# A change to a kernel

A Trainium2 kernel in raw Bass. Each change is traced through the code before it is run; then its result is given, and at the end why.

## The inputs

The reference program's inputs, by name, type and shape:

~~~text
x: float32 [2, 512, 128]
ctx_1024: float32 [2, 77, 128]
mask_1x1xSxS2_if1: int32 [1, 1, 512, 77]
mask_Bx1xSxS2_ik1: int32 [2, 1, 512, 77]
mask_BxS2_bk0: bool [2, 77]
L0_attn_ln_gamma: float32 [128]
L0_attn_ln_beta: float32 [128]
L0_attn_W_qkv: float32 [128, 384]
L0_attn_b_qkv: float32 [384]
L0_attn_W_proj: float32 [128, 128]
L0_attn_b_proj: float32 [128]
L0_xattn_conv_w: float32 [4, 128, 128]
L0_xattn_conv_b: float32 [128]
L0_ffn_keys: float32 [16, 128]
L0_ffn_w1: float32 [16, 512, 128]
L0_ffn_b1: float32 [16, 512]
L0_ffn_w2: float32 [16, 128, 512]
L0_ffn_b2: float32 [16, 128]
L0_ffn_rw: float32 [16, 128]
L0_ffn_rb: float32 [16]
L1_attn_gamma: float32 [128]
L1_attn_Wq: float32 [128, 1024]
L1_attn_Wkv: float32 [128, 2048]
L1_attn_W_bilinear: float32 [16, 64, 64]
L1_attn_Wo: float32 [1024, 128]
L1_xattn_Wq: float32 [128, 128]
L1_xattn_bq: float32 [128]
L1_xattn_Wk: float32 [128, 128]
L1_xattn_bk: float32 [128]
L1_xattn_Wv: float32 [128, 128]
L1_xattn_bv: float32 [128]
L1_xattn_Wo: float32 [128, 128]
L1_xattn_bo: float32 [128]
L1_ffn_packed_weight: int32 [4096]
L1_ffn_weight_scale: float32 [1]
L1_ffn_bias: float32 [128]
L2_attn_qw: float32 [128, 128]
L2_attn_kw: float32 [128, 128]
L2_attn_vw: float32 [128, 128]
L2_attn_ow: float32 [128, 128]
L2_xattn_Wq: float32 [128, 128]
L2_xattn_Wk: float32 [128, 128]
L2_xattn_Wv: float32 [128, 128]
L2_xattn_Wo: float32 [128, 128]
L2_xattn_bo: float32 [128]
L2_ffn_router_w: float32 [4, 128, 4]
L2_ffn_router_b: float32 [4, 4]
L2_ffn_ln_g: float32 [4, 4, 128]
L2_ffn_ln_b: float32 [4, 4, 128]
L2_ffn_w1: float32 [4, 4, 128, 512]
L2_ffn_b1: float32 [4, 4, 512]
L2_ffn_w2: float32 [4, 4, 512, 128]
L2_ffn_b2: float32 [4, 4, 128]
L3_attn_w_qkv: float32 [128, 384]
L3_attn_b_qkv: float32 [384]
L3_attn_w_fc: float32 [128, 128]
L3_attn_b_fc: float32 [128]
L3_xattn_Wq: float32 [128, 128]
L3_xattn_bq: float32 [128]
L3_xattn_Wk: float32 [128, 128]
L3_xattn_bk: float32 [128]
L3_xattn_Wv: float32 [128, 128]
L3_xattn_bv: float32 [128]
L3_xattn_Wo: float32 [128, 128]
L3_xattn_bo: float32 [128]
L3_ffn_Wg: float32 [16, 128]
L3_ffn_W1: float32 [16, 128, 128]
L3_ffn_W2: float32 [16, 64, 128]
L3_ffn_Ws1: float32 [128, 256]
L3_ffn_Ws2: float32 [128, 128]
~~~

## The kernel

This version passes the check below. Parts that the changes do not touch are left out, as marked.

~~~python
from contextlib import ExitStack
import concourse.bass as bass
from concourse import mybir
import numpy as np
F32 = mybir.dt.float32
F32R = mybir.dt.float32r
BF16 = mybir.dt.bfloat16
I32 = mybir.dt.int32
U8 = mybir.dt.uint8
ACT = mybir.ActivationFunctionType
ALU = mybir.AluOpType
X_AXIS = mybir.AxisListType.X
P = 128
B, S, D = 2, 512, 128
T = B * S
NT = T // P
QT = S // P
SC = 77
H, DH = 16, 8
WH = 64
HF = 512
# ... lines 22 to 49 left out
    at, out = 0, {}
# ... lines 51 to 61 left out
def shape_constants():
    k = np.zeros((P, K_N), np.float32)
    def put(name, a):
        at, n = K_AT[name]
        k[:, at:at + n] = a
    put("ident", np.eye(P))
    rot = np.zeros((P, P))
# ... lines 69 to 85 left out
    put("l1_cos", np.tile(np.cos(emb), (2, 1)))
    put("l1_sin", np.tile(np.sin(emb), (2, 1)))
# ... lines 88 to 100 left out
    def up(self, n=1):
        self.total += n
        return self.sem, n
    def at(self, n):
        return self.sem, self.base + n
class Signals:
# ... lines 107 to 112 left out
    def settle(self):
        for s in self.by_name.values():
            s.base = s.total
def build(nc, x_in, ctx_in, mask1_in, mask2_in, mask3_in, packed_in, const_in, weights_in, weights1_in, weights3_in, cols_in,
# ... lines 117 to 120 left out
    signals = Signals(nc)
    bank = ctx.enter_context(nc.psum_tensor("bank", [P, 8, HF], F32))
# ... lines 123 to 127 left out
    def K(name):
        at, n = K_AT[name]
        return consts[:, at:at + n]
    def W(name, a=0, b=None):
        table, tile = (W_AT, weights) if name in W_AT else (W1_AT if name in W1_AT else W3_AT, weights13)
        at, n = table[name]
        return tile[:, at + a:at + (n if b is None else b)]
    def C(name, i=0):
        at, _ = C_AT[name]
        return cols[:, at + i:at + i + 1]
    def R(name, a=0, b=None):
        at, n = R_AT[name]
        return rows[:, at + a:at + (n if b is None else b)]
    ident = K("ident")
    x_tok = sb("x_tok", [P, NT, D])
    x_feat = sb("x_feat", [P, T])
    hat_feat = sb("hat_feat", [P, T])
# ... lines 145 to 147 left out
    rstd = sb("rstd", [P, NT])
    ctx_tok = sb("ctx_tok", [P, B, D])
    ctx_feat = sb("ctx_feat", [P, B * SC])
    identb = sb("identb", [P, P], BF16)
    causal_s = sb("causal_s", [P, P], BF16)
    causal_st = sb("causal_st", [P, P], BF16)
    ones32 = sb("ones32", [P, 32])
    q_feat = sb("q_feat", [P, T])
# ... lines 156 to 170 stand in the diff
    max_wide = sb("max_wide", [P, QT, P])
    o_feat = sb("o_feat", [P, HF])
    o_sums = sb("o_sums", [P, HF])
    o_tok = sb("o_tok", [P, B, QT, P])
    rsum = sb("rsum", [P, QT, 4])
    att_feat = sb("att_feat", [P, 8, T])
    NW = 4
    wring = probs[:, :, :, :].rearrange("p a b n -> p (a b n)").rearrange("p (w n) -> p w n", w=NW)
# ... lines 179 to 184 stand in the diff
    scratch = flat[:, 2 * T:2 * T + 7 * HF]
    x_keep = att_feat[:, 7, :].rearrange("p (t d) -> p t d", d=D)
    zeros = o_sums
    lg = sb("lg", [P, NT, 24])
    lg_rep = sb("lg_rep", [P, NT, 24])
    top8 = sb("top8", [P, NT, 8])
    top_in = sb("top_in", [P, NT, 8])
    picked = sb("picked", [P, NT, 16])
    small = sb("small", [P, NT, 4])
    loads = {n: nc.alloc_semaphore(n) for n in ("ld_const", "ld_x", "ld_w", "ld_w1", "ld_w3", "ld_ctx")}
    expert_loaded = [nc.alloc_semaphore(f"expert_loaded{i}") for i in range(NW)]
    expert_total = [0]
    done_q = signals("dve_step")
    def steps(eng, sig):
        def step(ins):
# ... lines 200 to 205 stand in the diff
        def _(sp):
            sp.dma_start(consts[:, :], const_in).then_inc(loads["ld_const"], 16)
            sp.dma_start(x_tok[:, :, :], x_in.rearrange("b (t p) d -> p (b t) d", p=P)).then_inc(loads["ld_x"], 16)
            sp.dma_start(cols[:, :], cols_in).then_inc(loads["ld_const"], 16)
            sp.dma_start(rows[:, :], rows_in.partition_broadcast(P)).then_inc(loads["ld_const"], 16)
            sp.dma_start(ctx_tok[0:SC, :, :], ctx_in.rearrange("b s d -> s b d")).then_inc(loads["ld_ctx"], 16)
            sp.dma_start(weights[:, :], weights_in).then_inc(loads["ld_w"], 16)
            sp.dma_start(weights13[:, 0:W1_N], weights1_in).then_inc(loads["ld_w1"], 16)
        @block.gpsimd
        def _(pool):
            pool.memset(KS[:, :, :, :].bitcast(F32), 0.0).then_inc(*init_done.up())
            pool.memset(QM[:, :, :].bitcast(F32), 0.0)
            pool.memset(v_aug[:, :, :, :], 0.0).then_inc(*init_done.up())
            pool.memset(max_wide[:, :, :], 0.0)
            pool.memset(ones32[:, :], 1.0)
            pool.memset(gate_parts[:, :].bitcast(F32), 0.0)
            pool.memset(zeros[:, :], 0.0).then_inc(*init_done.up())
            pool.wait_ge(*init_done.at(3))
            pool.memset(v_aug[:, :, :, DH:DH + 1], 1.0)
        @block.vector
        def _(dve):
            dve.wait_ge(loads["ld_const"], 48)
            dve.tensor_copy(identb[:, :], ident)
# ... lines 229 to 240 stand in the diff
            pe.wait_ge(loads["ld_x"], 16)
            for hf in range(2):
                for q in range(QT):
                    ins = pe.transpose(bank[:, hf, q * P:(q + 1) * P], x_tok[:, hf * QT + q, :], ident)
                ins.then_inc(*t_done.up())
            pe.wait_ge(loads["ld_ctx"], 16)
            for b in range(B):
# ... lines 248 to 250 left out
        def _(act):
            for hf in range(2):
                act.wait_ge(*t_done.at(hf + 1))
                act.copy(x_feat[:, hf * HF:(hf + 1) * HF], bank[:, hf, :])
            act.wait_ge(*t_done.at(3))
            act.copy(ctx_feat[:, :], bank[:, 2, 0:B * SC])
    signals.settle()
    def weights_here(pe):
        pe.wait_ge(loads["ld_w"], 16)
        for name in layer_loads:
            pe.wait_ge(loads[name], 16)
    layer_loads = []
    def norm_stage(terms=None, bias=None, residual_scale=None, norm=True, target="x", affine=None, store=False,
# ... lines 264 to 266 left out
        step_sig = signals("dve_step")
# ... lines 268 to 270 left out
        with nc.Block() as block:
            if terms is not None:
                @block.gpsimd
                def _(pool):
                    if bias is not None:
                        for hf in range(2):
                            half = slice(hf * QT, (hf + 1) * QT)
                            pool.tensor_tensor(res_tok[:, half, :], x_tok[:, half, :],
                                               bias.unsqueeze(1).broadcast_to([P, QT, D]), ALU.add
                                               ).then_inc(*res_done.up())
# ... lines 281 to 355 left out
            if store:
                @block.sync
                def _(sp):
                    view = out.rearrange("b (t p) d -> p (b t) d", p=P)
                    for hf in range(2):
                        sp.wait_ge(*tok_done.at(hf + 1))
                        half = slice(hf * QT, (hf + 1) * QT)
                        sp.dma_start(view[:, half, :], x_tok[:, half, :]).then_inc(*stored.up(16))
                    sp.wait_ge(*stored.at(32))
        signals.settle()
    def project_stage(source, wq, wk, wv, bq, bk, bv, cos=None, sin=None, bilinear=None, wide=False):
        proj, proj_used, raw, v_done, rotated, rot_used = (
            signals(n) for n in ("proj", "proj_used", "raw", "v_done", "rotated", "rot_used"))
        final, hi_done, bil_in = signals("final"), signals("hi_done"), signals("bil_in")
        step_sig = signals("dve_step")
        rotary = cos is not None
        ready = {}
        items = [(n, hf) for n in range(2) for hf in range(2)]
        feats = (q_feat, k_feat)
        with nc.Block() as block:
            @block.tensor
            def _(pe):
# ... lines 378 to 386 left out
                if rotary:
                    for i, (n, hf) in enumerate(items):
                        pe.wait_ge(*raw.at(i + 1))
# ... lines 390 to 399 left out
            def _(act):
                for i, (n, hf) in enumerate(items):
# ... lines 402 to 408 left out
                    ins.then_inc(*raw.up())
# ... lines 410 to 418 left out
                else:
                    for i, (n, hf) in enumerate(items):
                        act.wait_ge(*(rot_used if rotary else raw).at(i + 1))
                        hi = parts[("q_hi", "k_hi")[n]]
                        act.copy(hi[:, hf * HF:(hf + 1) * HF], feats[n][:, hf * HF:(hf + 1) * HF]
                                 ).then_inc(*hi_done.up())
            @block.vector
            def _(dve):
# ... lines 427 to 441 left out
                if rotary:
                    for i, (n, hf) in enumerate(items):
# ... lines 444 to 448 left out
                        dve.tensor_tensor(f, f, tmp, ALU.add).then_inc(*rot_used.up())
                if not wide:
                    for i, (n, hf) in enumerate(items):
                        dve.wait_ge(*hi_done.at(i + 1))
                        sl = slice(hf * HF, (hf + 1) * HF)
                        dve.tensor_tensor(parts[("q_lo", "k_lo")[n]][:, sl], feats[n][:, sl],
                                          parts[("q_hi", "k_hi")[n]][:, sl].bitcast(F32), ALU.subtract)
            if wide:
                @block.gpsimd
                def _(pool):
# ... lines 459 to 464 stand in the diff
        units = [(b, 0) for b in range(B)] if wide else [(b, g) for g in range(4) for b in range(B)]
        NU = len(units)
        MX_BANKS = [0, 1] if wide else [0, 1, 2]
        ST_BANKS = [2, 3] if wide else [3, 4, 5]
        NX, NS = len(MX_BANKS), len(ST_BANKS)
        NG = QT * NJ
        PVB, MISC, SUMS, SUMT = 6, 7, 5, 4
        LEAD = 1 if wide else 3
# ... lines 473 to 484 left out
        step_sig = signals("dve_step")
# ... lines 486 to 496 left out
        with nc.Block() as block:
            if not wide:
                @block.sync
                def _(sp):
                    for g in range(4):
                        if g >= NB_:
                            sp.wait_ge(*built.at(3 * B * (g - NB_ + 1)))
                            sp.wait_ge(*first_built.at(2 * B * (g - NB_ + 1)))
# ... lines 505 to 510 left out
                def _(pool):
                    for u, (b, g) in enumerate(units):
# ... lines 513 to 515 left out
                        if u >= 2:
                            pool.wait_ge(*st_done.at((u - 1) * NG))
                        for j in range(1, 4):
                            pool.tensor_scalar(KS[0:96, s, j, :], k_base(g)[0:96, tok], K("stack")[0:96, j:j + 1],
                                               None, ALU.mult).then_inc(*built.up())
            @block.tensor
            def _(pe):
                def max_step(u, i):
# ... lines 524 to 530 left out
                    if n >= NX:
                        pe.wait_ge(*mx_used.at(n - NX + 1))
# ... lines 533 to 539 left out
                    ins.then_inc(*mx_done.up())
# ... lines 541 to 546 left out
                def turn_maxima(u):
                    pe.wait_ge(*mp_done.at(u + 1))
# ... lines 549 to 555 left out
                    ins.then_inc(*mt_done.up())
                def scores(u, n):
                    kt, j = divmod(n, NJ)
                    m = u * NG + n
                    if n == 0:
                        pe.wait_ge(*m_ready.at(u + 1))
                    if m >= NS:
                        pe.wait_ge(*exp_done.at(m - NS + 1))
                    lo = kt * P if causal else 0
# ... lines 565 to 570 left out
                    ins.then_inc(*st_done.up())
                def values(u, kt):
                    b, g = units[u]
                    pe.wait_ge(*exp_done.at(u * NG + (kt + 1) * NJ))
                    if kt == 0 and u >= 1:
                        pe.wait_ge(*o_ready.at(u))
                    lo = kt * P if causal else 0
# ... lines 578 to 590 left out
                    ins.then_inc(*pv_done.up())
                def turn_result(u):
                    pe.wait_ge(*o_ready.at(u + 1))
                    if u + 1 < NU:
                        pe.wait_ge(*m_ready.at(u + 2))
# ... lines 596 to 630 left out
            def _(dve):
                step = steps(dve, step_sig)
                def reduce_step(u, i):
# ... lines 634 to 636 left out
                    dve.wait_ge(*mx_done.at(n + 1))
                    if wide:
                        o = max_wide[:, q, (64, 0)[j]:(64, 0)[j] + 1]
                        if i == 0 and u >= 1:
                            dve.wait_ge(*mt_done.at(u))
# ... lines 642 to 644 left out
                    ins.then_inc(*mx_used.up())
                    return ins
                def split_maxima(u):
                    if wide:
                        dve.wait_ge(*mx_used.at((u + 1) * NJ * QT))
                        dve.sem_inc(*mp_done.up())
                        return
                    dve.wait_ge(*mx_used.at((u + 1) * NJ * QT))
                    if u >= 1:
                        dve.wait_ge(*mt_done.at(u))
                    step(dve.tensor_copy(max_parts[:, :, 0:4], neg_max[:, :, :]))
                    dve.tensor_tensor(max_parts[:, :, 4:8], neg_max[:, :, :], max_parts[:, :, 0:4].bitcast(F32),
                                      ALU.subtract).then_inc(*mp_done.up())
                def normalise(u):
# ... lines 659 to 693 left out
            def _(act):
                def maxima_rows(u):
                    act.wait_ge(*mt_done.at(u + 1))
                    if wide:
                        act.copy(wide_q[64:65, u, 0, :], bank[64:65, MISC, :])
                        act.copy(wide_q[0:1, u, 1, :], bank[0:1, MISC, :]).then_inc(*m_ready.up())
                    else:
                        act.copy(QM[96:104, u % 2, :], bank[0:8, MISC, :]).then_inc(*m_ready.up())
                def build_first(u):
# ... lines 703 to 705 left out
                    if u >= 2:
                        act.wait_ge(*st_done.at((u - 1) * NG))
                    act.copy(QM[0:96, s, :], q_base(g)[0:96, tok]).then_inc(*first_built.up())
                    act.activation(KS[0:96, s, 0, :], k_base(g)[0:96, tok], ACT.Copy, scale=K("stack")[0:96, 0:1]
                                   ).then_inc(*first_built.up())
                def exponentials(u, n):
                    kt, j = divmod(n, NJ)
                    m = u * NG + n
                    act.wait_ge(*st_done.at(m + 1))
                    if j == 0 and u * QT + kt >= 2:
                        act.wait_ge(*pv_done.at(u * QT + kt - 1))
                    lo = kt * P if causal else 0
                    act.activation(probs[:, kt % 2, j, lo:S], bank[:, ST_BANKS[m % NS], lo:S], ACT.Exp, scale=scale).then_inc(*exp_done.up())
                def copy_result(u):
                    act.wait_ge(*pv_done.at((u + 1) * QT))
                    if u >= 1:
                        act.wait_ge(*ot_done.at(u))
                    if wide:
                        act.copy(o_sums[0:64, :], bank[0:64, SUMS, :])
                    act.copy(o_feat[:, :], bank[:, PVB, :]).then_inc(*o_ready.up())
                def flush_copy(u, k):
                    b = units[u][0]
                    act.wait_ge(*fl_done.at(k))
                    act.copy(att_feat[:, chunk, b * S:(b + 1) * S], bank[:, MISC, :]).then_inc(*fl_used.up())
# ... lines 730 to 748 left out
    def cross_stage(wname, bq, bk, bv, mask_src, mask_bool, heads, scale, fill, mask_tiles):
        wq, wk, wv = (W(wname, 128 * i, 128 * i + 128) for i in range(3))
        dh = P // heads
        HB = max(heads // 4, 1)
        NB = heads // HB
# ... lines 754 to 758 left out
        step_sig, e_used, msk = signals("dve_step"), signals("e_used"), signals("msk")
        pool_step = signals("pool_step")
        at = [T]
# ... lines 762 to 780 left out
        with nc.Block() as block:
            @block.sync
            def _(sp):
                n, dst = mask_src(raw_mask)
                sp.dma_start(dst, n).then_inc(*m_ld.up(16))
# ... lines 786 to 864 left out
            def _(dve):
# ... lines 866 to 889 left out
                for t in range(NT):
# ... lines 891 to 893 left out
                    src = bank[:, 0:NB, 0:HB * SC].rearrange("p n (h k) -> p n h k", k=SC)
# ... lines 895 to 912 left out
            def _(pool):
                pool.wait_ge(*nb_done.at(1))
                for t in range(NT):
                    pool.wait_ge(*s_used.at(t + 1))
                    pool.tensor_tensor(sc, sc, neg[:, tiles(t), :].unsqueeze(1).broadcast_to([P, heads, SC]), ALU.add
                                       ).then_inc(*mx_ok.up())
# ... lines 919 to 921 left out
    def route_stage(terms, bias, experts, top_k, renormalise, distance=False):
# ... lines 923 to 926 left out
        step_sig = signals("dve_step")
        sq = scratch[:, 0:T]
        with nc.Block() as block:
# ... lines 930 to 945 left out
            def _(dve):
                step = steps(dve, step_sig)
                if distance:
                    dve.wait_ge(loads["ld_w"], 16)
                    dve.tensor_tensor(kk_sq, W("l0_keys"), W("l0_keys"), ALU.mult).then_inc(*kk_done.up())
                    for t in range(NT):
                        ins = dve.tensor_tensor_reduce(out=sum_tok[:, t, :], in0=x_tok[:, t, :], in1=x_tok[:, t, :],
                                                       scale=1.0, scalar=0.0, op0=ALU.mult, op1=ALU.add,
# ... lines 954 to 979 left out
                dve.tensor_tensor(lg[:, :, 0:E], lg[:, :, 0:E], top8[:, :, 0:1].broadcast_to([P, NT, E]),
                                  ALU.subtract).then_inc(*s_ready.up())
# ... lines 982 to 987 left out
                dve.tensor_reduce(gate_sum[:, :], gates[:, :, 0:E], X_AXIS, ALU.add).then_inc(*g_done.up())
# ... lines 989 to 992 left out
            def _(act):
                act.wait_ge(*s_ready.at(1))
                act.activation(lg[:, :, 0:E], lg[:, :, 0:E], ACT.Exp).then_inc(*x_done.up())
                act.wait_ge(*gt_done.at(1))
                rows16 = bank[0:16, 4:6, :].rearrange("p a n -> p (a n)")
                act.copy(gate_rows, rows16)
                act.copy(gate_parts[0:16, :], rows16).then_inc(*hi_ok.up())
# ... lines 1000 to 1003 left out
    ones128 = sb("ones128", [P, P])[:, :]
    def expert_stage(source, experts, b1, b2, affine=None):
# ... lines 1006 to 1015 left out
        def slot(e):
            return (first + e) % NW
# ... lines 1018 to 1021 left out
        with nc.Block() as block:
# ... lines 1023 to 1055 left out
            def _(act):
                for i, (e, hf, f) in enumerate(seq):
                    act.wait_ge(*up_done.at(i + 1))
                    if i >= 3:
                        act.wait_ge(*h_ready.at(i - 2))
                    act.activation(g_buf[:, i % 3, :], bank[:, (0, 1, 2)[i % 3], :], ACT.Gelu, bias=C(*b1(e, f))
                                   ).then_inc(*gelu_done.up())
                for hf in range(2):
                    act.wait_ge(*y_ok.at(hf + 1))
                    act.copy(y_feat[:, hf * HF:(hf + 1) * HF], bank[:, 6 + hf, :])
            @block.vector
            def _(dve):
                for i, (e, hf, f) in enumerate(seq):
# ... lines 1069 to 1076 left out
                    if f == NFT - 1:
                        dve.wait_ge(*h_ready.at(i + 1))
                        dve.sem_inc(*gate_used.up())
            if affine is not None:
                @block.gpsimd
                def _(pool):
                    for e in range(experts):
                        if e >= 2:
                            pool.wait_ge(*up_done.at((e - 1) * 8))
                        pool.tensor_scalar(XE[:, e % 2, :], source[:, :], affine(e)[0], affine(e)[1], ALU.mult,
                                           ALU.add).then_inc(*xe_ok.up())
# ... lines 1088 to 1092 left out
    def emit_loads(block, w_used):
# ... lines 1094 to 1098 left out
        def _(sp):
            for n in todo:
                if n - NW >= first:
                    sp.wait_ge(*dn_done.at((n - NW - first + 1) * 8))
                src = l0_experts[n, :, :] if n < 16 else l2_experts[n - 16, :, :]
                sp.dma_start(wring[:, n % NW, :], src).then_inc(expert_loaded[n % NW], 16)
    def gated_stage():
# ... lines 1106 to 1111 left out
        with nc.Block() as block:
            @block.tensor
            def _(pe):
                for i in range(len(seq) + 1):
                    if i < len(seq):
                        p_, hf = seq[i]
# ... lines 1118 to 1132 left out
                    if i >= 1:
                        p_, hf = seq[i - 1]
# ... lines 1135 to 1167 left out
    def memory_stage():
        TC = (SC - 4) // 4 + 1
        conv_ok, moved = signals("conv_ok"), signals("moved")
        with nc.Block() as block:
            @block.tensor
            def _(pe):
                for b in range(B):
                    for r in range(4):
                        lo = b * S + 256 + r
                        ins = pe.matmul(bank[:, 0, b * 32:b * 32 + TC], W("l0_conv", r * P, r * P + P),
                                        x_feat[:, lo:lo + 4 * (TC - 1) + 1:4], start=(r == 0), stop=(r == 3))
                ins.then_inc(*conv_ok.up())
            @block.gpsimd
            def _(pool):
                for b in range(B):
                    o = b * S
                    pool.tensor_copy(y_feat[:, o:o + 256 - TC], x_feat[:, o + TC:o + 256])
                    pool.tensor_copy(y_feat[:, o + 256:o + S - SC], x_feat[:, o + 256 + SC:o + S])
                    pool.tensor_copy(y_feat[:, o + S - SC:o + S], ctx_feat[:, b * SC:(b + 1) * SC])
            @block.scalar
            def _(act):
                act.wait_ge(*conv_ok.at(1))
                for b in range(B):
                    act.activation(y_feat[:, b * S + 256 - TC:b * S + 256], bank[:, 0, b * 32:b * 32 + TC],
                                   ACT.Identity, bias=C("conv_b"))
        signals.settle()
    def ternary_stage():
        w_ld, tq_done, wt_in, wt_done = (signals(n) for n in ("w_ld", "tq_done", "wt_in", "wt_done"))
        v_clear = signals("v_clear")
        step_sig = signals("dve_step")
        MAGIC = 1.5 * 2.0 ** 23
        amax, scl, inv = small[:, :, 0], small[:, :, 1], small[:, :, 2]
        with nc.Block() as block:
            @block.sync
            def _(sp):
                for s in range(4):
                    sp.dma_start(tern_i[32 * s:32 * s + 32, :], packed_in.rearrange("(o i) -> o i", i=P)
                                 ).then_inc(*w_ld.up(16))
# ... lines 1206 to 1213 stand in the diff
                step = steps(dve, step_sig)
                dve.wait_ge(*w_ld.at(64))
                for s in range(4):
                    r = slice(32 * s, 32 * s + 32)
                    ins = dve.tensor_scalar(tern_i[r, :], tern_i[r, :], 2 * s, 3, ALU.logical_shift_right,
                                            ALU.bitwise_and)
                step(ins)
                step(dve.tensor_copy(tern_f[:, :], tern_i[:, :]))
# ... lines 1222 to 1227 left out
                step(dve.reciprocal(inv, scl))
                for t in range(NT):
                    ins = dve.tensor_scalar(sum_tok[:, t, :], x_tok[:, t, :], scl[:, t:t + 1], MAGIC, ALU.mult,
                                            ALU.add)
                step(ins)
                step(dve.tensor_scalar(sum_tok[:, :, :], sum_tok[:, :, :], MAGIC, 127.0, ALU.subtract, ALU.min))
                for t in range(NT):
                    ins = dve.tensor_scalar(sum_tok[:, t, :], sum_tok[:, t, :], -128.0, inv[:, t:t + 1], ALU.max,
# ... lines 1236 to 1241 stand in the diff
                pe.transpose(bank[:, 0, 0:P], tern_f[:, :], ident).then_inc(*wt_done.up())
                for hf in range(2):
                    pe.wait_ge(*tq_done.at(hf + 1))
                    for q in range(QT):
                        ins = pe.transpose(bank[:, 1 + hf, q * P:(q + 1) * P], sum_tok[:, hf * QT + q, :], ident)
                    ins.then_inc(*wt_done.up())
            @block.scalar
            def _(act):
                act.wait_ge(*wt_done.at(1))
                act.copy(tern_w[:, :], bank[:, 0, 0:P])
                for hf in range(2):
                    act.wait_ge(*wt_done.at(2 + hf))
                    act.copy(y_feat[:, hf * HF:(hf + 1) * HF], bank[:, 1 + hf, :])
# ... lines 1255 to 1261 left out
            def _(pool):
                pool.tensor_copy(x_keep[:, :, :], x_tok[:, :, :])
    def prepare_stage():
        with nc.Block() as block:
            @block.vector
            def _(dve):
                step = steps(dve, signals("dve_step"))
                dve.wait_ge(loads["ld_w"], 16)
                step(dve.memset(ones128[:, :], 1.0))
                dve.scalar_tensor_tensor(out=route_w[:, :], in0=W("l0_keys"), scalar=2.0, in1=W("l0_rw"),
                                         op0=ALU.mult, op1=ALU.add)
        signals.settle()
    def pair_stage():
        with nc.Block() as block:
            @block.vector
            def _(dve):
                for p_ in range(8):
# ... lines 1279 to 1295 stand in the diff
    project_stage(hat_feat, W("l0_qkv", 0, 128), W("l0_qkv", 128, 256), W("l0_qkv", 256, 384), C("l0_bqkv", 0),
                  C("l0_bqkv", 1), R("l0_bv"))
    attention_stage(rsD, guard=True)
    norm_stage([(att_feat[:, 0, :], W("l0_proj"))], bias=R("l0_bproj"))
    memory_stage()
    norm_stage([(y_feat, ident)])
    route_stage([(x_feat, route_w[:, :])], R("l0_rb"), 16, 4, True, distance=True)
# ... lines 1303 to 1316 stand in the diff
                "q", H, rsD, 1e9 / rsD, lambda t: t % QT)
    norm_stage([(att_feat[:, 0, :], W("l1x", 384, 512))], bias=R("l1x_bo"))
    ternary_stage()
    norm_stage([(y_feat, tern_w[:, :])], bias=R("l1f_bias"))
    project_stage(x_feat, W("l2_attn", 0, 128), W("l2_attn", 128, 256), W("l2_attn", 256, 384), None, None, None,
                  K("l2_cos"), K("l2_sin"))
    attention_stage(rsD, causal=True)
    norm_stage([(att_feat[:, 0, :], W("l2_attn", 384, 512))])
# ... lines 1325 to 1332 left out
        expert_stage(hat_feat, 4, lambda e, f, l=l: ("l2_b1", l * 16 + e * 4 + f), W("l2_b2", l * P, l * P + P)[0:16, :],
                     affine=lambda e, l=l: (C("l2_g", l * 4 + e), C("l2_b", l * 4 + e)))
# ... lines 1335 to 1352 left out
    at = 0
# ... lines 1354 to 1365 left out
    for p_ in range(8):
# ... lines 1367 to 1418 left out
~~~

## The check

Each version is built for the chip and then run in the instruction-level simulator with its race detector on. The run must end, and the outputs must be finite and agree with the reference within bounds. A version can fail by a data race, a semaphore race, a deadlock, NaN or inf, wrong values, a read of memory that it has not written, or a refusal by the build. The simulator fills memory that was never written with NaN and refuses most reads of bytes that still belong to an earlier tile. The race detector takes semaphore waits and drains, with what follows from them, as order. Queue order serves between TensorE's matmuls and transposes, except in the row-tile case below; on another engine it does not order a compute instruction's write after an earlier compute instruction's read, whatever the distance. It also counts as data races, when nothing orders them, two engines on one PSUM bank and 32-partition quadrant, reads included; two matmuls from different row tiles of one tiling mode into one bank and quadrant; and two Pool instructions in which different Q7 cores both read or both write the same 16 partitions, the cores being counted from each operand's start partition. A wait on an engine's compute instruction covers its earlier compute instructions. Most reads of SBUF or PSUM bytes last written under another tensor's name are refused, padding included.

## Change 1, to the kernel above

~~~diff
--- before.py
+++ after.py
@@ -156,15 +156,14 @@
     k_feat = sb("k_feat", [P, T])
     operands = sb("operands", [P, 4, T])
     parts = {n: operands[:, i, :].bitcast(F32R) for i, n in enumerate(("q_hi", "q_lo", "k_hi", "k_lo"))}
-    wide_q = operands[:, 0:2, :].rearrange("p b (a n) -> p b a n", a=2)
-    wide_k = operands[:, 2:4, :].rearrange("p b (a n) -> p b a n", a=2)
     rot_tmp = y_feat
     res_tok = operands[:, 0, :].rearrange("p (t d) -> p t d", d=D)
     sum_tok = k_feat[:, :].rearrange("p (t d) -> p t d", d=D)
     KS = sb("KS", [P, 2, 4, HF], F32R)
     QM = sb("QM", [P, 2, HF], F32R)
     v_aug = sb("v_aug", [P, NT, H, 32])
-    v_wide = v_aug[:, :, :, :].rearrange("p a b c -> p (a b c)")[:, 0:T].rearrange("p (t n) -> p t n", t=NT)
+    v_wide = v_aug[:, :, :, :].rearrange("p a b c -> p (a b c)")[:, 0:2 * T].rearrange(
+        "p (s t n) -> p s t n", s=2, t=NT)
     probs = sb("probs", [P, 2, 4, HF])
     neg_max = sb("neg_max", [P, QT, 4])
     max_parts = sb("max_parts", [P, QT, 8], F32R)
@@ -179,6 +178,10 @@
     sel = sb("sel", [P, 16, P], F32R)
     gate_parts = sb("gate_parts", [P, T], F32R)
     gate_rows = q_feat[0:16, :]
+    def wide_q(slot, j):
+        if slot == 0:
+            return sel[:, :, :].rearrange("p a n -> p (a n)")[:, j * T:(j + 1) * T].rearrange("p (x n) -> p x n", x=2)
+        return QM[:, :, :] if j == 0 else gate_parts[:, :].rearrange("p (x n) -> p x n", x=2)
     gates = sb("gates", [P, NT, 16])
     gate_sum = sb("gate_sum", [P, NT])
     flat = att_feat[:, :, :].rearrange("p a n -> p (a n)")
@@ -200,6 +203,12 @@
             ins.then_inc(*sig.up())
             eng.wait_ge(sig.sem, sig.total)
         return step
+    def constant_rows(dve):
+        for j in range(4):
+            for s in range(2):
+                dve.tensor_scalar(KS[96:128, s, j, :], zeros[96:128, :], K("marks")[96:128, j:j + 1], None, ALU.add)
+        for e in range(16):
+            dve.tensor_scalar(sel[:, e, :], zeros[:, 0:P], K("sel")[:, e:e + 1], None, ALU.add)
     with nc.Block() as block:
         t_done, init_done = signals("t_done"), signals("init_done")
         @block.sync
@@ -229,12 +238,7 @@
             dve.tensor_copy(causal_s[:, :], K("causal_s"))
             dve.tensor_copy(causal_st[:, :], K("causal_st"))
             dve.wait_ge(*init_done.at(3))
-            for j in range(4):
-                for s in range(2):
-                    dve.tensor_scalar(KS[96:128, s, j, :], zeros[96:128, :], K("marks")[96:128, j:j + 1], None,
-                                      ALU.add)
-            for e in range(16):
-                dve.tensor_scalar(sel[:, e, :], zeros[:, 0:P], K("sel")[:, e:e + 1], None, ALU.add)
+            constant_rows(dve)
         @block.tensor
         def _(pe):
             pe.wait_ge(loads["ld_const"], 48)
@@ -459,6 +463,281 @@
                     for hf in range(2):
                         pool.memset(wide_q[64:65, hf, 0, :], 0.0)
                         pool.memset(wide_q[0:1, hf, 1, :], 0.0)
+        signals.settle()
+    def wide_stage():
+        units = [(p_, b) for p_ in range(8) for b in range(B)]
+        NU, NG = len(units), 2 * QT
+        MX, ST, PVB, SUMS, MISC, PJ = (0, 1), (2, 3), 4, 5, 6, 7
+        Q, RQ, KK, RK, V, BIL = range(6)
+        PIECE_AT = {0: Q, 1: RQ, 2: KK, 3: RK, 4: V, 5: BIL}
+        MAXIMA_AT = {3: (0, 1), 4: (2, 3), 5: (4, 5), 6: (6, 7)}
+        (proj_done, proj_read, cos_done, rot_done, hi_done, lo_done, m_clear, mx_done, mx_used, mp_done, mt_done,
+         m_ready, st_done, exp_done, pv_done, res_copied, att_done) = (signals(n) for n in (
+             "proj_done", "proj_read", "cos_done", "rot_done", "hi_done", "lo_done", "m_clear", "mx_done", "mx_used",
+             "mp_done", "mt_done", "m_ready", "st_done", "exp_done", "pv_done", "res_copied", "att_done"))
+        op_loaded = [[signals(f"op_loaded{s}{j}") for j in range(2)] for s in range(2)]
+        step_sig = signals("dve_step")
+        part_buf = operands[:, :, :].rearrange("p n t -> p (n t)").rearrange("p (s n t) -> p s n t", s=2, n=4)
+        cos_buf = o_tok[:, :, :, :].rearrange("p b q d -> p (b q d)").rearrange("p (n t) -> p n t", n=2)
+        rot_buf = rot_tmp[:, :].rearrange("p (n t) -> p n t", n=2)
+        def slot(u):
+            return u % 2
+        def raw(u, n):
+            return (q_feat, k_feat)[n][:, slot(u) * HF:(slot(u) + 1) * HF]
+        def part(u, n, low):
+            return part_buf[:, slot(u), 2 * n + low, :]
+        def q_tile(u, j, ab):
+            return wide_q(slot(u), j)[:, ab, :]
+        def k_tile(u, j, ab):
+            return KS[:, slot(u), 2 * j + ab, :]
+        def values_of(u):
+            return v_wide[:, (u // 2) % 2, :, :]
+        with nc.Block() as block:
+            @block.sync
+            def _(sp):
+                for u in range(NU):
+                    sp.wait_ge(*lo_done.at(2 * u + 2))
+                    if u >= 2:
+                        sp.wait_ge(*st_done.at((u - 1) * NG))
+                    for j in range(2):
+                        own, other = slice(64 * j, 64 * j + 64), slice(64 - 64 * j, 128 - 64 * j)
+                        q_hi, q_lo, k_hi, k_lo = (part(u, n, low)[own, :] for n in range(2) for low in range(2))
+                        moves = [(q_tile(u, j, 0)[own, :], q_hi), (q_tile(u, j, 1)[own, :], q_hi),
+                                 (q_tile(u, j, 0)[other, :], q_lo),
+                                 (k_tile(u, j, 0)[own, :], k_hi), (k_tile(u, j, 0)[other, :], k_hi),
+                                 (k_tile(u, j, 1)[own, :], k_lo)]
+                        for to, src in moves:
+                            sp.dma_start(to.bitcast(F32), src).then_inc(*op_loaded[slot(u)][j].up(16))
+            @block.tensor
+            def _(pe):
+                weights_here(pe)
+                def project(u, piece):
+                    p_, b = units[u]
+                    c = slice(p_ * P, (p_ + 1) * P)
+                    x = hat_feat[:, b * S:(b + 1) * S]
+                    if 6 * u + piece:
+                        pe.wait_ge(*proj_read.at(6 * u + piece))
+                    if piece == BIL:
+                        pe.wait_ge(*rot_done.at(2 * u + 2))
+                    if piece == V:
+                        for q in range(QT):
+                            ins = pe.matmul(bank[:, PJ, q * P:(q + 1) * P], x[:, q * P:(q + 1) * P],
+                                            W("l1_wv", c.start, c.stop), start=True, stop=True)
+                    else:
+                        w, operand = {Q: (W("l1_wq", c.start, c.stop), x), KK: (W("l1_wk", c.start, c.stop), x),
+                                      RQ: (K("rot"), raw(u, 0)), RK: (K("rot"), raw(u, 1)),
+                                      BIL: (W("l1_bil", c.start, c.stop), raw(u, 1))}[piece]
+                        ins = pe.matmul(bank[:, PJ, :], w, operand, start=True, stop=True)
+                    ins.then_inc(*proj_done.up())
+                def maxima(u, i):
+                    j, q = divmod(i, QT)
+                    n = u * NG + i
+                    if q == 0:
+                        pe.wait_ge(*op_loaded[slot(u)][j].at(96 * (u // 2 + 1)))
+                    if i == 0:
+                        pe.wait_ge(*m_clear.at(u + 1))
+                    if n >= 2:
+                        pe.wait_ge(*mx_used.at(n - 1))
+                    for ab in range(2):
+                        ins = pe.matmul(bank[:, MX[n % 2], :], q_tile(u, j, ab)[:, q * P:(q + 1) * P],
+                                        k_tile(u, j, ab), start=(ab == 0), stop=(ab == 1))
+                    ins.then_inc(*mx_done.up())
+                def turn_maxima(u):
+                    pe.wait_ge(*mp_done.at(u + 1))
+                    for q in range(QT):
+                        ins = pe.transpose(bank[:, MISC, q * P:(q + 1) * P], max_wide[:, q, :], ident)
+                    ins.then_inc(*mt_done.up())
+                def scores(u, n):
+                    kt, j = divmod(n, 2)
+                    m = u * NG + n
+                    if n == 0:
+                        pe.wait_ge(*m_ready.at(u + 1))
+                    if m >= 2:
+                        pe.wait_ge(*exp_done.at(m - 1))
+                    for ab in range(2):
+                        ins = pe.matmul(bank[:, ST[m % 2], :], k_tile(u, j, ab)[:, kt * P:(kt + 1) * P],
+                                        q_tile(u, j, ab), start=(ab == 0), stop=(ab == 1))
+                    ins.then_inc(*st_done.up())
+                def values(u, kt):
+                    p_, b = units[u]
+                    pe.wait_ge(*exp_done.at(u * NG + 2 * kt + 2))
+                    if kt == 0 and u >= 1:
+                        pe.wait_ge(*res_copied.at(u))
+                    for to, operand in ((PVB, values_of(u)[:, b * QT + kt, :]), (SUMS, ones128)):
+                        for j in range(2):
+                            r = slice(64 * j, 64 * j + 64)
+                            ins = pe.matmul(bank[r, to, :], operand[:, r], probs[:, kt % 2, j, :],
+                                            start=(kt == 0), stop=(kt == QT - 1))
+                    ins.then_inc(*pv_done.up())
+                for u in range(2):
+                    for piece in range(6):
+                        project(u, piece)
+                for i in range(NG):
+                    maxima(0, i)
+                turn_maxima(0)
+                for u in range(NU):
+                    for n in range(NG):
+                        scores(u, n)
+                        if u + 1 < NU:
+                            for i in MAXIMA_AT.get(n, ()):
+                                maxima(u + 1, i)
+                        if n in PIECE_AT and u + 2 < NU:
+                            project(u + 2, PIECE_AT[n])
+                        if n % 2 == 1 and u * QT + n // 2 >= 1:
+                            values(*divmod(u * QT + n // 2 - 1, QT))
+                        if n == NG - 1 and u + 1 < NU:
+                            turn_maxima(u + 1)
+                values(NU - 1, QT - 1)
+            @block.scalar
+            def _(act):
+                def copy_piece(u, piece):
+                    p_, b = units[u]
+                    act.wait_ge(*proj_done.at(6 * u + piece + 1))
+                    if piece == V:
+                        act.copy(values_of(u)[:, b * QT:(b + 1) * QT, :],
+                                 bank[:, PJ, :].rearrange("p (t n) -> p t n", n=P)).then_inc(*proj_read.up())
+                    else:
+                        act.copy(raw(u, 0 if piece == Q else 1), bank[:, PJ, :]).then_inc(*proj_read.up())
+                def high(u, n):
+                    if n == 0:
+                        act.wait_ge(*rot_done.at(2 * u + 1))
+                        act.copy(part(u, 0, 0).bitcast(F32R), raw(u, 0)).then_inc(*hi_done.up())
+                    else:
+                        act.wait_ge(*proj_done.at(6 * u + BIL + 1))
+                        act.copy(part(u, 1, 0).bitcast(F32R), bank[:, PJ, :]).then_inc(*hi_done.up())
+                def maxima_rows(u):
+                    act.wait_ge(*mt_done.at(u + 1))
+                    act.copy(q_tile(u, 0, 1)[64:66, :], bank[64:66, MISC, :])
+                    act.copy(q_tile(u, 1, 1)[0:2, :], bank[0:2, MISC, :]).then_inc(*m_ready.up())
+                def exponentials(u, n):
+                    kt, j = divmod(n, 2)
+                    m = u * NG + n
+                    act.wait_ge(*st_done.at(m + 1))
+                    if j == 0 and u * QT + kt >= 2:
+                        act.wait_ge(*pv_done.at(u * QT + kt - 1))
+                    act.activation(probs[:, kt % 2, j, :], bank[:, ST[m % 2], :], ACT.Exp, scale=WH ** -0.5
+                                   ).then_inc(*exp_done.up())
+                def copy_result(u):
+                    act.wait_ge(*pv_done.at((u + 1) * QT))
+                    if u >= 1:
+                        act.wait_ge(*att_done.at(u))
+                    act.copy(o_sums[:, :], bank[:, SUMS, :])
+                    act.copy(o_feat[:, :], bank[:, PVB, :]).then_inc(*res_copied.up())
+                for u in range(2):
+                    copy_piece(u, Q)
+                    copy_piece(u, KK)
+                    high(u, 0)
+                    copy_piece(u, V)
+                    high(u, 1)
+                maxima_rows(0)
+                for u in range(NU):
+                    for n in range(NG):
+                        exponentials(u, n)
+                        if u + 2 < NU:
+                            if n in PIECE_AT and PIECE_AT[n] in (Q, KK, V):
+                                copy_piece(u + 2, PIECE_AT[n])
+                            if n == 3:
+                                high(u + 2, 0)
+                            if n == 5:
+                                high(u + 2, 1)
+                        if n == 1 and u >= 1:
+                            copy_result(u - 1)
+                        if n == NG - 1 and u + 1 < NU:
+                            maxima_rows(u + 1)
+                copy_result(NU - 1)
+            @block.vector
+            def _(dve):
+                step = steps(dve, step_sig)
+                def rotate(u, n):
+                    dve.wait_ge(*proj_done.at(6 * u + (RQ, RK)[n] + 1))
+                    ins = dve.tensor_tensor(rot_buf[:, n, :], bank[:, PJ, :], K("l1_sin"), ALU.mult)
+                    ins.then_inc(*proj_read.up())
+                    dve.wait_ge(*proj_read.at(6 * u + (RQ, RK)[n] + 1))
+                    dve.wait_ge(*cos_done.at(2 * u + n + 1))
+                    dve.tensor_tensor(raw(u, n), cos_buf[:, n, :], rot_buf[:, n, :], ALU.add).then_inc(*rot_done.up())
+                def low(u, n):
+                    dve.wait_ge(*hi_done.at(2 * u + n + 1))
+                    if n == 0:
+                        dve.tensor_tensor(part(u, 0, 1).bitcast(F32R), raw(u, 0), part(u, 0, 0), ALU.subtract
+                                          ).then_inc(*lo_done.up())
+                    else:
+                        dve.tensor_tensor(part(u, 1, 1).bitcast(F32R), bank[:, PJ, :], part(u, 1, 0), ALU.subtract
+                                          ).then_inc(*lo_done.up())
+                        dve.wait_ge(*lo_done.at(2 * u + 2))
+                        dve.sem_inc(*proj_read.up())
+                def reduce_maxima(u, i):
+                    j, q = divmod(i, QT)
+                    n = u * NG + i
+                    dve.wait_ge(*mx_done.at(n + 1))
+                    dve.tensor_reduce(neg_max[:, q, 1 - j:2 - j], bank[:, MX[n % 2], :], X_AXIS, ALU.max,
+                                      negate=True).then_inc(*mx_used.up())
+                def split_maxima(u):
+                    dve.wait_ge(*mx_used.at((u + 1) * NG))
+                    if u >= 1:
+                        dve.wait_ge(*mt_done.at(u))
+                    hi, lo = max_wide[:, :, 0:65:64], max_wide[:, :, 1:66:64]
+                    step(dve.tensor_copy(hi.bitcast(F32R), neg_max[:, :, 0:2]))
+                    dve.tensor_tensor(lo.bitcast(F32R), neg_max[:, :, 0:2], hi, ALU.subtract
+                                      ).then_inc(*mp_done.up())
+                def invert(u, q):
+                    if q == 0:
+                        dve.wait_ge(*res_copied.at(u + 1))
+                    sl = o_sums[:, q * P:(q + 1) * P]
+                    ins = dve.reciprocal(sl, sl)
+                    if q == QT - 1:
+                        step(ins)
+                def normalise(u):
+                    p_, b = units[u]
+                    dve.tensor_tensor(att_feat[:, p_, b * S:(b + 1) * S], o_feat[:, :], o_sums[:, :], ALU.mult
+                                      ).then_inc(*att_done.up())
+                for u in range(2):
+                    rotate(u, 0)
+                    rotate(u, 1)
+                    low(u, 0)
+                    low(u, 1)
+                for i in range(NG):
+                    reduce_maxima(0, i)
+                split_maxima(0)
+                for u in range(NU):
+                    for n in range(NG):
+                        if u + 1 < NU:
+                            for i in MAXIMA_AT.get(n, ()):
+                                reduce_maxima(u + 1, i)
+                            if n == 6:
+                                split_maxima(u + 1)
+                        if u + 2 < NU:
+                            if n in (1, 3):
+                                rotate(u + 2, n // 2)
+                            if n == 3:
+                                low(u + 2, 0)
+                            if n == 5:
+                                low(u + 2, 1)
+                        if u >= 1 and n in (2, 3, 4):
+                            for q in {2: (0, 1), 3: (2,), 4: (3,)}[n]:
+                                invert(u - 1, q)
+                            if n == 4:
+                                normalise(u - 1)
+                for q in range(QT):
+                    invert(NU - 1, q)
+                normalise(NU - 1)
+            @block.gpsimd
+            def _(pool):
+                for s in range(2):
+                    for j in range(2):
+                        other = slice(64 - 64 * j, 128 - 64 * j)
+                        pool.memset(wide_q(s, j)[other, 1, :].bitcast(F32), 0.0)
+                        ins = pool.memset(KS[other, s, 2 * j + 1, :].bitcast(F32), 1.0)
+                    ins.then_inc(*m_clear.up())
+                for u in range(NU):
+                    for n in range(2):
+                        pool.wait_ge(*proj_read.at(6 * u + (Q, KK)[n] + 1))
+                        if u >= 1:
+                            pool.wait_ge(*rot_done.at(2 * u + n - 1))
+                        pool.tensor_tensor(cos_buf[:, n, :], raw(u, n), K("l1_cos"), ALU.mult).then_inc(*cos_done.up())
+                    if u >= 2:
+                        pool.wait_ge(*st_done.at((u - 1) * NG))
+                        pool.memset(q_tile(u, 0, 1)[64:66, :].bitcast(F32), 0.0)
+                        pool.memset(q_tile(u, 1, 1)[0:2, :].bitcast(F32), 0.0).then_inc(*m_clear.up())
         signals.settle()
     def attention_stage(scale, causal=False, wide=False, guard=False, chunk=0):
         NJ = 2 if wide else 4
@@ -1206,8 +1485,11 @@
                 sp.dma_start(weights13[:, 0:W3_N], weights3_in).then_inc(loads["ld_w3"], 16)
             @block.gpsimd
             def _(pool):
+                pool.memset(zeros[:, :], 0.0).then_inc(*v_clear.up())
+                pool.memset(QM[:, :, :].bitcast(F32), 0.0)
+                pool.memset(gate_parts[:, :].bitcast(F32), 0.0)
                 pool.memset(v_aug[:, :, :, :], 0.0).then_inc(*v_clear.up())
-                pool.wait_ge(*v_clear.at(1))
+                pool.wait_ge(*v_clear.at(2))
                 pool.memset(v_aug[:, :, :, DH:DH + 1], 1.0)
             @block.vector
             def _(dve):
@@ -1236,6 +1518,8 @@
                                             ALU.mult)
                     if t % QT == QT - 1:
                         ins.then_inc(*tq_done.up())
+                dve.wait_ge(*v_clear.at(1))
+                constant_rows(dve)
             @block.tensor
             def _(pe):
                 pe.wait_ge(*wt_in.at(1))
@@ -1279,17 +1563,6 @@
                     for a in range(2):
                         dve.tensor_scalar(sel[:, p_, a * 64:(a + 1) * 64], ones128[:, 0:64],
                                           K("sel")[:, 2 * p_ + a:2 * p_ + a + 1], None, ALU.mult)
-    def widen_stage():
-        ready = signals("prep")
-        with nc.Block() as block:
-            @block.gpsimd
-            def _(pool):
-                pool.memset(operands[:, :, :], 0.0).then_inc(*ready.up())
-                pool.wait_ge(*ready.at(1))
-                for b in range(B):
-                    pool.memset(wide_k[64:65, b, 0, :], 1.0)
-                    pool.memset(wide_k[0:1, b, 1, :], 1.0)
-        signals.settle()
     prepare_stage()
     rsD = float(DH) ** -0.5
     norm_stage(target="hat", affine=(C("l0_g"), C("l0_b")))
@@ -1303,14 +1576,8 @@
     expert_stage(x_feat, 16, lambda e, f: ("l0_b1", e * 4 + f), W("l0_b2")[0:16, :])
     norm_stage([(y_feat, ident)])
     layer_loads.append("ld_w1")
-    widen_stage()
     norm_stage(target="hat", affine=(C("l1_g"), None))
-    for p_ in range(8):
-        c = slice(p_ * P, (p_ + 1) * P)
-        project_stage(hat_feat, W("l1_wq", c.start, c.stop), W("l1_wk", c.start, c.stop),
-                      W("l1_wv", c.start, c.stop), None, None, None, K("l1_cos"), K("l1_sin"),
-                      bilinear=W("l1_bil", c.start, c.stop), wide=True)
-        attention_stage(WH ** -0.5, wide=True, chunk=p_)
+    wide_stage()
     norm_stage([(att_feat[:, p_, :], W("l1_wo", p_ * P, p_ * P + P)) for p_ in range(8)])
     cross_stage("l1x", C("l1x_bq"), C("l1x_bk"), R("l1x_bv"),
                 lambda raw: (mask1_in.rearrange("a b (t p) k -> p (a b t) k", p=P), raw[:, 0:QT, :].bitcast(I32)),
~~~

### Trace

1. The hunks in order.
- Hunk 1 drops the views `wide_q`, `wide_k`; `v_wide` becomes `[P, 2, NT, 128]` over the first 2·T columns of `v_aug`.
- Hunk 2 adds `wide_q(slot, j)`: slot 0 in `sel`, slot 1 in `QM` or `gate_parts`, all F32R.
- Hunks 3 and 4 move the `KS` marks and `sel` fill into `constant_rows`.
- Hunk 5 adds `wide_stage`: 16 units, banks MX 0-1, ST 2-3, PVB 4, SUMS 5, MISC 6, PJ 7, new signals, SBUF-to-SBUF DMAs on SP.
- Hunks 6 and 7: `ternary_stage` clears `zeros`, `QM`, `gate_parts`, counts `v_clear` to 2, reruns `constant_rows`.
- Hunks 8 and 9 remove `widen_stage` and the projection/attention loop, and call `wide_stage()`.

2. Shapes. `sel` holds 2048 columns: two j × two ab × 512. `QM` and `gate_parts` hold 1024 each. `part_buf` is 4096 = 2×4×512. `cos_buf` and `rot_buf` are 1024 = 2×512. `v_aug` has 4096 columns, 2048 used. No new tensor is allocated.

3. Is each new operand legal? The DMAs are `sp.dma_start(to.bitcast(F32), src)` with `src` an F32 view of `operands`: same dtype, no cast, so SP may issue them. The destinations, however, are `sel`, `QM`, `gate_parts` and `KS`, which the matmuls of `maxima` and `scores` read as F32R. Whether the build accepts an F32-typed DMA write into an F32R matmul operand, the Trainium skill does not say; the old staging DMAs at lines 505 to 510 are left out. In `split_maxima`, `hi.bitcast(F32R)` is written and read back as F32; strides of 64 over columns 0, 64 and 1, 65 fit in 128. `low(u, 1)` and `rotate` each take one PSUM input. Pool touches only SBUF.

4. Bank PJ. `proj_read` rises once per piece: Q, KK, V by ACT, RQ, RK by DVE, BIL by `dve.sem_inc` after `lo_done.at(2u+2)`. Piece k waits `proj_read.at(6u+piece)`, and its reader waits `proj_done.at(6u+piece+1)`, so the increments form one chain. For BIL, ACT reads PJ in `high(u, 1)`, then DVE after `hi_done.at(2u+2)`; the two readers of bank 7 never overlap. The BIL matmul waits `rot_done.at(2u+2)` for rotated k.

5. Rotation. RQ matmul reads `raw(u,0)` after `proj_read` 6u+1. Pool reads it after the same count. DVE overwrites it after `proj_done` 6u+2 and `cos_done` 2u+1. `cos_buf[n]` is rewritten after `rot_done.at(2u+n-1)`, which is the add of unit u-1, n: for u=1, n=0, count 1; for u=15, n=1, count 30. `rot_buf[n]` is rewritten by DVE for u+1 after `proj_done`, which follows BIL(u), which waited `rot_done` 2u+2. ACT's overwrite of `raw(u+2,0)` follows `proj_read` 6u+6, after `lo_done` 2u+2, covering `low(u,0)`.

6. `part_buf` rewrite. `high(u+2,0)` writes the slot that the DMAs of u read. PE waited `op_loaded[slot][j].at(96*(u//2+1))` (six DMAs × 16 = 96) in `maxima(u)`, issued in trip u-1, before `project(u+2)` in trip u. That chain orders it. The next 96 on that semaphore are issued only after `st_done.at((u+1)*8)`, so no increments mix.

7. Is `m_clear` sound? Initial increments give 1 and 2; u=2 gives 3, matching `m_clear.at(u+1)`. The second increment is not gated by the wait for 1, but both come from Pool in order. The initial memsets touch `other` rows of ab=1; the DMAs touch `own` rows of ab=1 and all of ab=0. They are disjoint. Earlier readers of `sel` and `KS` lie in earlier blocks. Consecutive Pool writes start at partition 64 or 0. With cores counted from the start partition, do different cores write the same 16 partitions? `memset(...[64:128])` uses cores 0-3 for partitions 64-127, and `[0:64]` uses cores 0-3 for 0-63; repeated ranges map to the same cores. The later `tensor_tensor` into `cos_buf` starts at 0 and writes partitions 64-79 with core 4, while `memset(wide_q(s,0)[64:128])` writes them with core 0. If the rule counts partitions regardless of bytes, this is a conflict: the first `tensor_tensor` waits only `proj_read` 1, which does not descend from `m_clear`. If the rule needs shared bytes, it closes, since the tensors differ. The check's wording names partitions only.

8. The same pairing in steady state: `pool.memset(q_tile(u, 0, 1)[64:66, :]...)` writes partitions 64-65 with core 0, directly after `tensor_tensor(cos_buf[:, 1, :])`, where core 4 writes 64-79. Between them stands `st_done.at((u-1)*8)`, scores of u-2. `scores(u-2, 7)` comes on PE after `project(u, BIL)` at n=5, which waited `rot_done` 2u+2, after `cos_done` 2u+2. That direction is ordered. Next, the `cos_buf` write of u+1 waits `proj_read` 6u+7, after `project(u+1, Q)` in trip u-1, n=0. `m_clear.at(u+1)` is waited only in `maxima(u)` at trip u-1, n=3, later. So that pair is unordered under the partition reading. In `ternary_stage` all Pool writes start at 0.

9. Deadlock? Trip u: `maxima(u+1)` at n=3 needs DMAs of u+1 (`lo_done` from trip u-1, `st_done` 8u) and Pool's `m_clear` u+2, which precedes the cos of u+2 in Pool's queue. DVE at n=3: reduces, then `rotate(u+2,1)`; PE issues maxima 0, 1, then RK. ACT `high(u+2,0)` needs DVE's n=1. PE n=5 `values` and ACT `exponentials(u, 4)` waiting `pv_done` 4u+1 = `values(u,0)` at n=3: met. `copy_result(u-1)` waits `att_done` u-1, from trip u-1. No cycle.

10. Same-engine hazards. `neg_max` rewritten by `reduce_maxima(u+1)` after `mx_done`, which follows `turn_maxima(u)`, after `mp_done`. MISC rewritten after `m_ready` seen in `scores(u,0)`. `o_sums` rewritten after `att_done`. `invert` waits `res_copied`; the last steps. `v_wide` slot (u//2)%2, half b, is rewritten at u+4, projected in trip u+2, long after `values(u,3)`. `probs` rewrite waits `pv_done`. Banks 4, 5 wait `res_copied.at(u)`; the halves are column tiles.

11. Values. ab=0 gives q_hi·k_hi + q_lo·k_hi; ab=1 gives q_hi·k_lo plus ones × (−max hi, lo). Column 64 holds `neg_max[..,1]`, j=0, landing on rows 64-65 as copied. `ternary_stage` restores `zeros`, `QM`, `gate_parts`, `sel`, marks. `KS[0:96]` is rebuilt by attention. `max_wide` leftovers only reach unread rows. `cross_stage` lies between; its use of `zeros`, `KS`, `QM` is left out. `ones128` is still set.

12. Weighing. Semaphore counts, banks and arithmetic close. The candidates are a build refusal over F32R typing (step 3), unsupported by printed lines, and the Pool core rule (steps 7, 8). That rule, as worded, speaks of reads or writes of the same 16 partitions without bytes, and the unordered pair of the partition-64 memset and the partition-0 `cos_buf` write exists on every schedule. The forecast is a data race there, with a pass the next most likely outcome.

Verdict before the run: it fails with a data race (chance of passing: 40 in 100).

### Result

The version failed with a data race.

~~~text
RaceCondition: Serialization hazard (Pool instruction with Q7 core 0 writing SBUF partitions 64-79 then Pool instruction with Q7 core 4 writing SBUF partitions 64-79): the earlier instruction is Pool instruction #51 and engine Pool is only synchronized with Pool instructions through #45 when the current instruction issues; two Q7 cores both reading, or both writing, the same 16 SBUF partitions at the same time can corrupt data and hang the Pool engine (seen on trn2 hardware). Make the Pool engine wait for the earlier instruction's completion before it issues the current one.
Earlier instruction:
I-6953 :  PL Memset out=[dt.float32@KS_set+264704:[[4096, 64], [1, 512]]] mode=Const constant=1065353216 
Current instruction:
I-6957 :  PL TensorTensor wait:S[proj_read]>=1 out=[dt.float32@o_tok_set:[[1024, 128], [1, 512]]] in=[dt.float32@q_feat_set:[[1024, 128], [1, 512]], dt.float32@consts_set+552:[[2602, 128], [1, 512]]] op=AluOpType.mult  update:S[cos_done]++1
~~~

## Trying a fix

Step 7 found this: #51, the `KS` memset from partition 64, puts core 0 on partitions 64-79, where the first `cos_buf` write uses core 4; Pool is synchronized only through #45. Step 8 has the repeat. Pool must await its own `m_clear` after both memset groups.

~~~diff
--- before.py
+++ after.py
@@ -729,4 +729,5 @@
                         ins = pool.memset(KS[other, s, 2 * j + 1, :].bitcast(F32), 1.0)
                     ins.then_inc(*m_clear.up())
+                pool.wait_ge(*m_clear.at(2))
                 for u in range(NU):
                     for n in range(2):
@@ -739,4 +740,5 @@
                         pool.memset(q_tile(u, 0, 1)[64:66, :].bitcast(F32), 0.0)
                         pool.memset(q_tile(u, 1, 1)[0:2, :].bitcast(F32), 0.0).then_inc(*m_clear.up())
+                        pool.wait_ge(*m_clear.at(u + 1))
         signals.settle()
     def attention_stage(scale, causal=False, wide=False, guard=False, chunk=0):
~~~

Count 2 covers all eight opening memsets, and count `u + 1` covers both memsets of each later unit, before the next `cos_buf` write. Pool waits only on its own issued increments, so no cycle arises. The opposite direction is already ordered through `rot_done` and `st_done`. What remains is a fault that the early stop hid, in the rest of `wide_stage` or in left-out uses of the borrowed tensors; a pass is the likelier outcome. Chance of passing: 77 in 100.

The patched version passed the check.

The run confirms that waiting on `m_clear`, at count 2 and at `u + 1`, is enough for the whole check; no chip run was made. The patch cures the fault: each wait follows the partition-64 memsets and precedes the next `cos_buf` write. It gives up the overlap of the cores between those instructions. Neither wait was tested alone, so the run does not prove that the second is needed.

## Why change 1 failed

The deciding rule comes from the check and its message: where different Q7 cores both read, or both write, the same 16 partitions in two Pool instructions, the later one must be ordered after the earlier one's completion, even where the tensors differ. In the passing kernel, the partition-64 memset in `widen_stage` stood behind `pool.wait_ge(*ready.at(1))`.

The message reports corruption and hangs on trn2. The Trainium skill's "GPSIMD Engine Reference" agrees that consecutive Pool instructions are no barrier between cores.

The trace in hindsight. Step 7 decided the case. It named the `wide_q(s,0)` memset, while the message names the `KS` memset of the same loop and partitions.

The result settles step 7's doubt: the rule needs no shared bytes. The failing run stopped before step 8's pair, so that race was never reported by itself; the patched version orders it. Step 3's F32R doubt is settled: the build accepted the DMAs.

Step 3 left its doubt open because the old staging DMAs are left out, and step 11 could not see the left-out `cross_stage`; the patched version passed with both unchanged by the patch.

To carry over. When two Pool instructions start at different partitions, count the cores of each from its own start partition. If different cores both read, or both write, the same 16 partitions, check that waits or an explicit drain order the later instruction after the earlier one's completion, directly or through other engines, and in a loop check both directions.
